# A change to a kernel

A Trainium2 kernel in Tile. Each change is traced through the code before it is run; then its result is given, and at the end why.

## The inputs

From the reference program:

~~~python
kernel_name = 'mk_gnn_resnorm_d4_gnn_r8_2e389d'
~~~

The reference program's inputs, by name, type and shape:

~~~text
x: float32 [12500, 32]
src: int32 [200000]
dst: int32 [200000]
edge_attr_10: float32 [200000, 10]
edge_attr_3: float32 [200000, 3]
edge_attr_5: float32 [200000, 5]
edge_weight: float32 [200000]
edge_weight1: float32 [200000, 1]
L0_gnn_W: float32 [6, 8, 8]
L1_gnn_lambda_max: float32 [1]
L1_gnn_cheb_W: float32 [96, 32]
L1_gnn_cheb_b: float32 [32]
L1_gnn_gat_W_src: float32 [32, 32]
L1_gnn_gat_b_src: float32 [32]
L1_gnn_gat_W_dst: float32 [32, 32]
L1_gnn_gat_b_dst: float32 [32]
L1_gnn_gat_attn: float32 [1, 32]
L2_gnn_W1: float32 [10, 16]
L2_gnn_W2: float32 [16, 896]
~~~

## The kernel

This version passes the check below. Parts that the changes do not touch are left out, as marked.

~~~python
import math
from contextlib import ExitStack, nullcontext
from types import SimpleNamespace
import concourse.bass as bass
import concourse.tile as tile
from concourse import mybir
from concourse.bass import ds
from concourse.masks import make_identity
from concourse._compat import with_exitstack
F32 = mybir.dt.float32
I32 = mybir.dt.int32
I16 = mybir.dt.int16
# ... lines 13 to 15 left out
AX = mybir.AxisListType
# ... lines 17 to 20 left out
P = 128
N, E, D, M = 12500, 200000, 32, 8
NB = -(-N // P)
NP = NB * P
TAIL = N - (NB - 1) * P
U, GT = 4, 4
C = U * GT
NTICK = -(-E // (C * P))
NT = NTICK * C
NG = NTICK * GT
EP = NT * P
W = 2
NBW = NB + W
ST, DC, CH, PITCH, BF = 68, 6144, 3072, 13, 46
# ... lines 35 to 43 left out
class Graph:
    def __init__(self, ctx, tc, a):
# ... lines 46 to 67 left out
        with tc.tile_pool(name="pre", bufs=1) as pre, \
                tc.tile_pool(name="preps", bufs=2, space=PSUM) as pps:
# ... lines 70 to 76 left out
            nc.vector.tensor_reduce(mn[:, 0, :], blk, AX.X, ALU.min)
            nc.vector.tensor_reduce(mn[:, 1, :], blk, AX.X, ALU.max)
            K = NG // 4
            mm = pre.tile([K, 8], F32, name="mm")
            for k in range(2):
                for c in range(4):
                    t = pps.tile([K, P], F32, name="t")
                    nc.tensor.transpose(t, mn[:, k, c * K:(c + 1) * K], self.ident)
                    nc.vector.tensor_reduce(mm[:, k * 4 + c:k * 4 + c + 1], t, AX.X,
# ... lines 86 to 88 left out
            for k, o in ((0, self.b0), (1, span)):
                bc = pps.tile([P, NG], F32, name="bc")
                for c in range(4):
                    nc.tensor.matmul(bc[:, c * K:(c + 1) * K],
                                     mm[:, k * 4 + c:k * 4 + c + 1].to_broadcast([K, P]),
# ... lines 94 to 96 left out
            nc.vector.tensor_reduce(widest, span, AX.X, ALU.max)
# ... lines 98 to 103 left out
    def over_edges(self, name, gathers, tiles, body, engines=(DVE,), before=None, dt=F32, unroll=2,
# ... lines 105 to 109 left out
        with tc.tile_pool(name=f"{name}_pipe", bufs=1) as pool, \
                tc.tile_pool(name=f"{name}_oh", bufs=ohbufs) as ohp, tc.For_i(0, self.rounds, 1):
# ... lines 112 to 118 left out
            def gather(pipe, s, idx):
# ... lines 120 to 125 left out
                got = [g]
                for k, (shape, source) in enumerate(tiles):
                    t = pipe.intermediate_tile(shape, source(0).dtype, name=f"in{k}")
                    nc.sync.dma_start(t, source(s))
                    got.append(t)
                return tuple(got)
            def compute(pipe, s, got):
                g, *rest = got if isinstance(got, tuple) else (got,)
# ... lines 134 to 139 left out
            tc.For_i_pipelined([load, gather, compute], 0, NTICK, 1, pool=pool, unroll=unroll,
                               staged_num_bufs=bufs)
    def begin(self, b, before=None):
        nc = self.nc
        nc.vector.tensor_copy(self.bi, b[0:1, :])
        nc.vector.scalar_tensor_tensor(
            self.rel, b[:, :, None].to_broadcast([P, NG, U]), -float(P), self.dstf,
# ... lines 147 to 149 left out
    def straight_on(self, name, table, tiles, steps, order, before=None, bufs=2):
        nc, tc, a = self.nc, self.tc, self.a
        with tc.tile_pool(name=f"{name}_ix", bufs=1) as one, \
                tc.tile_pool(name=f"{name}_rows", bufs=2) as rows:
# ... lines 154 to 157 left out
            for t in range(NTICK + len(steps)):
                for k in order:
                    if 0 <= t - 1 - k < NTICK:
                        state[t - 1 - k] = steps[k](t - 1 - k, *state[t - 1 - k])
                if t >= NTICK:
                    continue
                g = rows.tile([P, C, table.shape[1]], table.dtype, name="g", bufs=bufs)
# ... lines 165 to 168 left out
                got = [g]
                for k, (shape, source, n) in enumerate(tiles):
                    i = rows.tile(shape, source(0).dtype, name=f"in{k}", bufs=n)
                    nc.sync.dma_start(i, source(t))
                    got.append(i)
                state[t] = got
    def block(self, k, after=(), engines=(DVE,)):
# ... lines 176 to 185 left out
    def add_to_nodes(self, psum, acc, b, oh, feat, width):
        nc = self.nc
        ps = psum.tile([P, W, width], F32, name="ps")
        for h in range(W):
            for u in range(U):
                nc.tensor.matmul(ps[:, h, :], oh[:, u, h * P:(h + 1) * P], feat(u),
                                 start=(u == 0), stop=(u == U - 1))
        to = acc[:, ds(b, W), 0:width]
        return nc.vector.tensor_tensor(to, to, ps, op=ALU.add)
class Counts:
    def __init__(self, ctx, tc, a, gr, dram):
        self.nc, self.tc, self.a, self.gr = tc.nc, tc, a, gr
        self.matrix = dram.tile([NP, 1 << PITCH], BF16, name="matrix")
        self.keyrow = dram.tile([NTICK, C * P], F32, name="keyrow")
# ... lines 200 to 202 left out
    def order(self, row16):
        nc, tc, a = self.nc, self.tc, self.a
        with tc.tile_pool(name="row", bufs=1) as rp, \
                tc.tile_pool(name="rowps", bufs=1, space=PSUM) as rps:
            dst = rp.tile([NTICK, C, P], I32, name="dst")
            nc.scalar.dma_start(dst.rearrange("s c e -> s (c e)"), a["dst_row"])
            src = rp.tile([NTICK, C, P], I32, name="src")
            nc.scalar.dma_start(src.rearrange("s c e -> s (c e)"), a["src_row"])
            r16 = rp.tile([NTICK, C * P], I16, name="r16")
            nc.vector.tensor_copy(r16, dst.rearrange("s c e -> s (c e)"))
            nc.scalar.dma_start(row16[:, :], r16)
            mn = rp.tile([NTICK, C], F32, name="mn")
            mx = rp.tile([NTICK, C], F32, name="mx")
            nc.vector.tensor_reduce(mn, dst, AX.X, ALU.min)
            nc.vector.tensor_reduce(mx, dst, AX.X, ALU.max)
            key = rp.tile([NTICK, C * P], I32, name="key")
            nc.vector.tensor_single_scalar(key, dst.rearrange("s c e -> s (c e)"), KEY - 1,
                                           op=ALU.bitwise_and)
            keyf = rp.tile([NTICK, C * P], F32, name="keyf")
# ... lines 222 to 224 left out
            nx = rp.tile([NTICK, 2 * C], F32, name="nx")
            nc.vector.memset(nx, 1.0e9)
            nc.vector.tensor_copy(nx[:, 0:C], mn)
            nc.sync.dma_start(nx[0:NTICK - 1, C:], mn[1:NTICK, :])
            mxn = rp.tile([NTICK, C], F32, name="mxn")
            nc.vector.memset(mxn, 0.0)
            nc.vector.tensor_copy(mxn[:, 0:C - 1], mx[:, 1:C])
            nc.scalar.dma_start(mxn[0:NTICK - 1, C - 1:C], mx[1:NTICK, 0:1])
            tick = rp.tile([NTICK, 1], F32, name="tick")
            nc.gpsimd.iota(tick, pattern=[[0, 1]], base=0, channel_multiplier=1,
                           allow_small_or_imprecise_dtypes=True)
            of = rp.tile([NTICK, 5], F32, name="of")
# ... lines 237 to 242 left out
            bad = rp.tile([NTICK, 6, C], F32, name="bad")
# ... lines 244 to 258 left out
            sums = rp.tile([NTICK, 1], F32, name="sums")
            nc.vector.tensor_reduce(sums, bad.rearrange("s k c -> s (k c)"), AX.X, ALU.add)
            one = rp.tile([NTICK, 1], F32, name="one")
            nc.vector.memset(one, 1.0)
            ps = rps.tile([1, 1], F32, name="ps")
            nc.tensor.matmul(ps, sums, one, start=True, stop=True)
            nc.vector.tensor_tensor(self.flag, self.gr.rounds_tile, ps, op=ALU.add)
# ... lines 266 to 271 left out
    def build(self):
        nc, tc, a, gr = self.nc, self.tc, self.a, self.gr
        T0, T1 = SA * C, ST * C
        with tc.tile_pool(name="cnt", bufs=1) as one, tc.tile_pool(name="cntw", bufs=2) as work, \
                tc.tile_pool(name="cntps", bufs=1, space=PSUM) as psum:
            val = one.tile([P, T1], BF16, name="val")
            nc.vector.memset(val, 0.0)
            with tc.If(self.simple() > 0):
# ... lines 280 to 287 left out
                at = one.tile([P, T1], I32, name="at")
                nc.vector.tensor_single_scalar(at, src, PITCH, op=ALU.logical_shift_left)
                nc.vector.tensor_tensor(at, at, dst, op=ALU.bitwise_or)
# ... lines 291 to 296 left out
                nc.vector.tensor_tensor(spare, spare, lane[:, :, None].to_broadcast([P, 16, KT]),
# ... lines 298 to 308 left out
                def place(eq, others, tiles, sp):
                    k = eq.shape[1]
                    nc.vector.tensor_tensor(eq[:, :, 0], eq[:, :, 0],
                                            wgtb[:, None, :].to_broadcast([P, k, P]), op=ALU.mult)
                    n = work.tile([P, k], F32, name=f"n{others}")
                    nc.vector.tensor_reduce(n, eq[:, :, 0:1 + others].rearrange("p k o e -> p k (o e)"),
                                            AX.X, ALU.add)
                    if others:
                        seen = work.tile([P, k], F32, name="seen")
                        nc.vector.tensor_reduce(seen, eq[:, :, 2], AX.X, ALU.add)
# ... lines 319 to 324 left out
                    nc.vector.tensor_tensor(to, tiles(at), sp, op=ALU.bitwise_xor)
# ... lines 326 to 335 left out
                for b in range((T1 - T0) // KT):
# ... lines 337 to 339 left out
                    nc.sync.dma_start(row[:, lo:hi].rearrange("p k e -> p (k e)"),
                                      keys[:, (t - 1 + lo) * P:(t - 1 + hi) * P]
                                      .to_broadcast([P, (hi - lo) * P]))
# ... lines 343 to 347 left out
                    for o, k in ((1, 0), (2, 1), (0, 2)):
                        nc.vector.tensor_tensor(eq[:, :, k], row[:, o:o + KT], key[:, t:t + KT, None]
                                                .to_broadcast([P, KT, P]), op=ALU.is_equal)
# ... lines 351 to 362 left out
                    nc.scalar.dma_start(row, self.keyrow.rearrange("s (c e) -> s c e", e=P)
                                        [0:SA, c, :][None].to_broadcast([P, SA, P]))
                    eq = work.tile([P, SA, 1, P], BF16, name="eqe")
                    nc.vector.tensor_tensor(eq[:, :, 0], row, key[:, c:T0:C, None]
                                            .to_broadcast([P, SA, P]), op=ALU.is_equal)
# ... lines 368 to 381 left out
            nc.vector.tensor_reduce(most[:, 0:1], val[:, 0:T0], AX.X, ALU.max)
            nc.vector.tensor_reduce(most[:, 1:2], val[:, T0:T1], AX.X, ALU.max)
            nc.vector.scalar_tensor_tensor(most[:, 0:1], most[:, 0:1], float(C), most[:, 1:2],
                                           op0=ALU.mult, op1=ALU.max)
            ps = psum.tile([1, P], F32, name="ps")
            nc.tensor.transpose(ps, most[:, 0:1], gr.ident)
            m = one.tile([1, 1], F32, name="m")
            nc.vector.tensor_reduce(m, ps, AX.X, ALU.max)
# ... lines 390 to 393 left out
def split3(nc, pool, name, y, shape, y3=None):
# ... lines 395 to 398 left out
    nc.scalar.copy(y3[:, :, 0, :], y)
    nc.vector.tensor_tensor(r, y, y3[:, :, 0, :], op=ALU.subtract)
    nc.scalar.copy(y3[:, :, 1, :], r)
    nc.vector.tensor_tensor(y3[:, :, 2, :], r, y3[:, :, 1, :], op=ALU.subtract)
    return y3
def layernorm(tc, x, add):
    nc = tc.nc
    with tc.tile_pool(name="ln", bufs=1) as pool:
# ... lines 407 to 411 left out
        nc.vector.tensor_reduce(m, y, AX.X, ALU.add)
        nc.vector.tensor_scalar(m, m, -1.0 / D, None, op0=ALU.mult)
        nc.vector.tensor_tensor(y, y, m[:, :, None].to_broadcast([P, NB, D]), op=ALU.add)
        nc.scalar.activation(sq, y, AF.Square)
        nc.vector.tensor_reduce(v, sq, AX.X, ALU.add)
# ... lines 417 to 419 left out
        nc.vector.tensor_tensor(x, y, v[:, :, None].to_broadcast([P, NB, D]), op=ALU.mult)
# ... lines 421 to 423 left out
    to = table.rearrange("(b p) d -> p b d", p=P)
# ... lines 425 to 428 left out
def kernel_body(ctx: ExitStack, tc: tile.TileContext, a: dict, out: bass.AP):
# ... lines 430 to 436 left out
    row16 = dram.tile([NTICK, C * P], I16, name="row16")
# ... lines 438 to 442 left out
    half = NB // 2
    for lo, hi in ((0, half), (half, NB - 1)):
# ... lines 445 to 449 left out
    with tc.tile_pool(name="l0a", bufs=1) as outer:
        acc = outer.tile([P, NB, D + 1], F32, name="acc")
        with tc.tile_pool(name="l0", bufs=1) as one, tc.tile_pool(name="l0w", bufs=2) as work:
# ... lines 453 to 459 left out
            with tc.tile_pool(name="l0ps", bufs=4, space=PSUM) as psum:
# ... lines 461 to 463 left out
                def body(s, gx, sh, block, onehot):
                    counts.clear(s, zero)
                    ft = work.tile([P, C, F0], F32, name="ft")
                    f0 = gx[:, :, 0:M]
                    f1 = gx[:, :, M:].rearrange("p c (m j) -> p c j m", j=3)
                    s1 = work.tile([P, C, 5], F32, name="s1")
                    nc.scalar.copy(s1[:, :, 0:3], sh[:, :, 1:4])
                    nc.scalar.copy(s1[:, :, 3:5], sh[:, :, 1:3])
                    fx = work.tile([P, C, 5, M], F32, name="fx")
                    nc.scalar.copy(fx[:, :, 0:3, :], f1)
                    nc.scalar.copy(fx[:, :, 3:5, :], f1[:, :, 0:2, :])
                    nc.gpsimd.memset(ft[:, :, F0 - 1:F0], 1.0)
                    def prod(o, p0, p1):
                        nc.vector.tensor_tensor(o, p0, p1, op=ALU.mult)
                    def cols(t, lo, n):
                        return t[:, :, lo:lo + n][:, :, :, None].to_broadcast([P, C, n, M])
                    def view(lo):
                        return ft[:, :, lo:lo + 3 * M].rearrange("p c (k m) -> p c k m", m=M)
                    prod(ft[:, :, 0:D], gx, sh[:, :, 0:1].to_broadcast([P, C, D]))
                    prod(view(32), f0[:, :, None, :].to_broadcast([P, C, 3, M]), cols(s1, 0, 3))
                    t3 = work.tile([P, C, M, 3], F32, name="t3")
                    prod(t3.rearrange("p c m j -> p c j m"), fx[:, :, 0:3, :], cols(s1, 0, 3))
                    nc.vector.tensor_reduce(ft[:, :, 56:64], t3, AX.X, ALU.add)
                    ta = work.tile([P, C, 3, M], F32, name="ta")
                    tb = work.tile([P, C, 3, M], F32, name="tb")
# ... lines 489 to 492 left out
                    for lo, step, k in ((1, 2, 1), (2, 4, 0), (5, 2, 3)):
                        nc.scalar.copy(a9[:, :, lo:lo + step + 1:step],
                                       sh[:, :, 4 + k:5 + k].to_broadcast([P, C, 2]))
                    nc.scalar.mul(a9[:, :, 4:5], sh[:, :, 6:7], 2 * S3)
                    for at, op in ((0, ALU.subtract), (8, ALU.add)):
                        nc.vector.scalar_tensor_tensor(a9[:, :, at:at + 1], sh[:, :, 6:7], -S3,
                                                       sh[:, :, 8:9], op0=ALU.mult, op1=op)
                    tc_ = work.tile([P, C, 3, M], F32, name="tc")
                    for j in range(3):
                        o = (ta, tb, tc_)[j]
                        prod(o, fx[:, :, j:j + 1, :].to_broadcast([P, C, 3, M]), cols(a9, 3 * j, 3))
                    nc.vector.tensor_tensor(ta, ta, tb, op=ALU.add)
                    nc.vector.tensor_tensor(view(88), ta, tc_, op=ALU.add)
                    for q in range(GT):
                        b, oh = block(q), onehot(q)
                        ps = psum.tile([F0, W * P], F32, name="psT")
                        for u in range(U):
                            nc.tensor.matmul(ps, ft[:, q * U + u, :], oh[:, u, :], start=(u == 0),
                                             stop=(u == U - 1))
                        to = accT[:, ds(b * P, W * P)]
                        done.append(nc.vector.tensor_tensor(to, to, ps, op=ALU.add))
                def sh(s):
                    return a["sh"][ds(s, 1)].rearrange("o p c k -> p (o c) k")
                with tc.If(counts.simple() > 0) as way:
                    done.clear()
                    with tc.tile_pool(name="l0oh", bufs=3) as ohp:
# ... lines 519 to 525 left out
            with tc.tile_pool(name="l0ps2", bufs=2, space=PSUM) as psum:
                per = 14
                for b in range(0, NB, per):
                    ps = psum.tile([P, per, D + 1], F32, name="pn")
                    for k in range(per):
                        nc.tensor.matmul(ps[:, k, :], accT[:, (b + k) * P:(b + k + 1) * P], wbig,
                                         start=True, stop=True)
                    nc.scalar.copy(acc[:, b:b + per, :], ps)
# ... lines 534 to 541 left out
    def sums(name, table, y3, t):
        with tc.If(counts.good > 0) as way:
            with tc.tile_pool(name=f"{name}f", bufs=1) as one, \
                    tc.tile_pool(name=f"{name}g", bufs=4) as rows, \
                    tc.tile_pool(name=f"{name}m", bufs=4) as mats, \
                    tc.tile_pool(name=f"{name}o", bufs=3) as ohp, \
                    tc.tile_pool(name=f"{name}d", bufs=1, space=PSUM) as psd, \
                    tc.tile_pool(name=f"{name}p", bufs=2, space=PSUM) as psum:
                src = one.tile([P, (NTICK - ST) * C], I32, name="src")
                nc.sync.dma_start(src, a["src_col"][:, ST * C:])
                nc.vector.tensor_copy(gr.bi, gr.b0[0:1, :])
                nc.vector.scalar_tensor_tensor(
                    gr.rel, gr.b0[:, :, None].to_broadcast([P, NG, U]), -float(P), gr.dstf,
# ... lines 555 to 562 left out
                def dense(h, b):
# ... lines 564 to 573 left out
                    for j in range(nj):
                        nc.scalar.copy(accT[:, j * 512:(j + 1) * 512], banks[j])
                    per = 12
                    for k in range(0, CH // P, per):
                        pt = psum.tile([P, per, D], F32, name="pt", tag="ps")
# ... lines 579 to 581 left out
                        nc.scalar.copy(t[:, h * (CH // P) + k:h * (CH // P) + k + per, :], pt)
                done, ends = 0, []
                for s in range(ST, NTICK):
                    g = rows.tile([P, C, 3 * D], BF16, name="g")
                    for c in range(C):
                        at = (s - ST) * C + c
                        nc.gpsimd.indirect_dma_start(
                            out=g[:, c, :], out_offset=None, in_=table[:, :],
                            in_offset=bass.IndirectOffsetOnAxis(ap=src[:, at:at + 1], axis=0))
                    until = len(units) * (s - ST + 1) // (NTICK - ST)
# ... lines 592 to 611 left out
        with way.Else():
            with tc.tile_pool(name=f"{name}s", bufs=1) as one, \
                    tc.tile_pool(name=f"{name}ps", bufs=4, space=PSUM) as psum:
# ... lines 615 to 623 left out
    with tc.tile_pool(name="l1", bufs=1) as one, ExitStack() as after:
# ... lines 625 to 631 left out
        nc.sync.dma_start(bch, a["cheb_b"][None, :].to_broadcast([P, D]))
        bsd = one.tile([P, 2, D], F32, name="bsd")
        nc.sync.dma_start(bsd[:, 0, :], a["gat_b_src"][None, :].to_broadcast([P, D]))
        nc.sync.dma_start(bsd[:, 1, :], a["gat_b_dst"][None, :].to_broadcast([P, D]))
        attn = one.tile([P, D], F32, name="attn")
        nc.sync.dma_start(attn, a["gat_attn"].to_broadcast([P, D]))
        lam = one.tile([P, 1], F32, name="lam")
        nc.sync.dma_start(lam, a["lambda_max"][None, :].to_broadcast([P, 1]))
# ... lines 640 to 644 left out
        with tc.tile_pool(name="cheb", bufs=1) as cp:
            X = cp.tile([P, NB, 3 * D], F32, name="X")
            t = cp.tile([P, NB, D], F32, name="t")
            y3 = cp.tile([P, NB, 3, D], BF16, name="y3")
            dinv_b = dinv[:, :, None].to_broadcast([P, NB, D])
            for layer in range(2):
                nc.scalar.copy(X[:, :, 0:D], x if layer == 0 else h)
                for k in range(2):
                    xk = X[:, :, k * D:(k + 1) * D]
                    xn = X[:, :, (k + 1) * D:(k + 2) * D]
                    nc.vector.tensor_tensor(t, xk, dinv_b, op=ALU.mult)
                    table = tables3[2 * layer + k]
                    with tc.tile_pool(name=f"sp{layer}{k}", bufs=1) as sp:
                        store_table(nc, table, split3(nc, sp, "y", t, (NB, D), y3))
                    sums(f"c{layer}{k}", table, y3, t)
                    nc.vector.tensor_tensor(t, t, dinv_b, op=ALU.mult)
                    nc.scalar.activation(xn, xk, AF.Copy, scale=re[:, 2 * k + 1:2 * k + 2])
                    nc.vector.scalar_tensor_tensor(xn, t, re[:, 2 * k:2 * k + 1], xn, op0=ALU.mult,
                                                   op1=ALU.add)
                    if k == 1:
                        nc.vector.tensor_tensor(xn, xn, X[:, :, 0:D], op=ALU.subtract)
                with tc.tile_pool(name=f"mm{layer}", bufs=3) as work, \
                        tc.tile_pool(name=f"mmps{layer}", bufs=2, space=PSUM) as psum:
                    for b in range(0, NB, 4):
                        n = min(4, NB - b)
                        pt = psum.tile([3 * D, 4, P], F32, name="pt")
                        for k in range(n):
                            nc.tensor.transpose(pt[:, k, :], X[:, b + k, :], ident)
                        xt = work.tile([3 * D, 4, P], F32, name="xt")
                        nc.scalar.copy(xt[:, :n, :], pt[:, :n, :])
# ... lines 675 to 677 left out
                        nc.vector.tensor_tensor(h[:, b:b + n, :], po[:, :n, :],
                                                bch[:, None, :].to_broadcast([P, n, D]), op=ALU.add)
# ... lines 680 to 683 left out
        with tc.tile_pool(name="gmm", bufs=3) as work, \
                tc.tile_pool(name="gmmps", bufs=2, space=PSUM) as psum:
            fs = work.tile([P, NB, D], F32, name="fs", bufs=1)
            fd = work.tile([P, NB, D], F32, name="fd", bufs=1)
            for b in range(0, NB, 4):
# ... lines 689 to 693 left out
                nc.scalar.copy(xt[:, :n, :], pt[:, :n, :])
# ... lines 695 to 698 left out
                for k, o in ((0, fs), (1, fd)):
                    nc.vector.tensor_tensor(o[:, b:b + n, :], po[:, :n, k, :],
                                            bsd[:, k:k + 1, :].to_broadcast([P, n, D]), op=ALU.add)
# ... lines 702 to 710 left out
        with tc.tile_pool(name="selp", bufs=1) as sp:
# ... lines 712 to 714 left out
            nc.vector.tensor_copy(sel, m[:, :, None].to_broadcast([3 * C, C, P]))
# ... lines 716 to 719 left out
        def attend(name, over, deep):
            with tc.tile_pool(name=f"{name}w", bufs=2) as work, \
                    tc.tile_pool(name=f"{name}o", bufs=deep) as keep, \
                    tc.tile_pool(name=f"{name}pr", bufs=2, space=PSUM) as psr, \
                    tc.tile_pool(name=f"{name}pp", bufs=1, space=PSUM) as psp:
                last = []
                def prep(s, gx, row):
                    oht = keep.tile([P, GT, W, U * P], BF16, name="oht")
                    pf = work.tile([P, C, 3, D], F32, name="pf", bufs=1)
                    for q in range(GT):
# ... lines 730 to 734 left out
                        ps = psp.tile([P, U, 3 * D], F32, name="pf")
                        for u in range(U):
                            for w in range(W):
                                i = nc.tensor.matmul(
                                    ps[:, u, :], oht[:, q, w, u * P:(u + 1) * P],
# ... lines 740 to 742 left out
                        nc.scalar.copy(pf[:, q * U:(q + 1) * U],
                                       ps.rearrange("p u (k d) -> p u k d", k=3))
# ... lines 745 to 749 left out
                    nc.vector.tensor_tensor(z, z, attn[:, None, :].to_broadcast([P, C, D]), op=ALU.mult)
                    lg = keep.tile([P, 1, C], F32, name="lg")
                    nc.vector.tensor_reduce(lg[:, 0, :], z, AX.X, ALU.add)
# ... lines 753 to 756 left out
                    nc.scalar.copy(lt, pt)
                    return gx, oht, lg, lt
                def main(s, gx, oht, lg, lt):
                    mo = work.tile([P, GT * W, 1], F32, name="mo")
                    mw = work.tile([P, GT * W, 1], F32, name="mw")
                    for q in range(GT):
                        pr = psr.tile([P, U * P], F32, name="pr")
                        for u in range(U):
                            i = nc.tensor.matmul(pr[:, u * P:(u + 1) * P], sel[:, q * U + u, :], lt,
# ... lines 766 to 771 left out
                        for w in range(W):
                            k = q * W + w
                            junk = work.tile([P, U * P], BF16, name="junk")
                            nc.vector.tensor_tensor_reduce(junk, pen[:, w, :], pr, 1.0, mo[:, k, :],
# ... lines 776 to 779 left out
                def post(s, gx, oht, lg, mo, mw):
# ... lines 781 to 790 left out
                    nc.vector.tensor_reduce(lm, pm, AX.X, ALU.add)
                    nc.vector.tensor_tensor(lm, lg[:, 0, :], lm, op=ALU.subtract)
                    nc.vector.tensor_scalar(lm, lm, 0.0, None, op0=ALU.min)
                    ft = work.tile([P, C, D + 1], F32, name="ft", bufs=1)
                    nc.scalar.activation(ft[:, :, D], lm, AF.Exp)
                    i = nc.vector.tensor_tensor(ft[:, :, 0:D], gx,
                                                ft[:, :, D:D + 1].to_broadcast([P, C, D]), op=ALU.mult)
                    f3 = split3(nc, work, "ft", ft, (C, D + 1))
                    for q in range(GT):
# ... lines 800 to 805 left out
                        nc.scalar.copy(oh, po)
                        b = gr.block(s * GT + q, [i])
                        ps = psp.tile([P, W, 3 * (D + 1)], F32, name="ps", bufs=2)
                        for w in range(W):
                            for u in range(U):
                                nc.tensor.matmul(ps[:, w, :], oh[:, u, w * P:(w + 1) * P],
                                                 f3[:, q * U + u].rearrange("p k d -> p (k d)"),
                                                 start=(u == 0), stop=(u == U - 1))
                        for w in range(W):
                            to = acc3[:, ds(b + w, 1), :].rearrange("p o f -> p (o f)")
                            nc.vector.scalar_tensor_tensor(to, to, mo[:, q * W + w, :], ps[:, w, :],
                                                           op0=ALU.mult, op1=ALU.add)
                over(prep, main, post)
        def rows_of(t):
            return row16[ds(t, 1), :].to_broadcast([P, C * P])
# ... lines 821 to 834 left out
        nc.vector.tensor_tensor(h, acc3[:, 0:NB, 0:D], den[:, :, None].to_broadcast([P, NB, D]),
# ... lines 836 to 839 left out
    with tc.tile_pool(name="l2a", bufs=1) as outer:
        acc3 = outer.tile([P, NBW, 3 * D], F32, name="acc3")
        nc.vector.memset(acc3, 0.0)
        with tc.tile_pool(name="l2", bufs=1) as one:
            ch = math.sqrt(2.0) / math.sqrt(10.0) / math.sqrt(16.0)
            vd = PW_V * INV_SQRT3 * ch
            ve = PW_V * math.sqrt(1.5) * ch
            R = P // U
            w1 = one.tile([U * 10, U, R], F32, name="w1")
            nc.vector.memset(w1, 0.0)
            wz = one.tile([P, 24, 16], F32, name="wz")
            wv = one.tile([P, 8, 16], F32, name="wv")
            with tc.tile_pool(name="w2p", bufs=1) as wp:
                scl = wp.tile([P, 3], F32, name="scl")
                nc.sync.dma_start(scl, a["w2_scale"])
                rv = wp.tile([P, 2, 8, 16], F32, name="rv")
                nc.vector.memset(rv, 0.0)
                for u in range(U):
                    nc.sync.dma_start(w1[u * 10:(u + 1) * 10, u, 0:16], a["W1"])
                    for e in range(2):
                        for k, r in enumerate(((0, 2, 4), (1, 3, 6))[e]):
                            nc.sync.dma_start(wz[u * R + e * 16:u * R + (e + 1) * 16,
                                                 k * 8:(k + 1) * 8, :], a["W2i"][:, r])
                        nc.scalar.dma_start(rv[u * R:u * R + 16, e], a["W2"][:, 5 + e])
                for k in range(3):
                    wk = wz[:, k * 8:(k + 1) * 8, :]
                    nc.vector.tensor_scalar(wk, wk, scl[:, k:k + 1], None, op0=ALU.mult)
                nc.vector.tensor_scalar(wv, rv[:, 0], vd, None, op0=ALU.mult)
                nc.vector.scalar_tensor_tensor(wv, rv[:, 1], -ve / 3.0, wv, op0=ALU.mult, op1=ALU.add)
            wzf = wz.rearrange("p o c -> p (o c)")
            wvf = wv.rearrange("p o i -> p (o i)")
            w1f = w1.rearrange("p u c -> p (u c)")
            xd3 = one.tile([P, NBW, 3, D], BF16, name="xd3")
            nc.vector.memset(xd3[:, NB:, :, :], 0.0)
            with tc.tile_pool(name="nv", bufs=1) as np_:
                split3(nc, np_, "xd", x, (NB, D), xd3[:, 0:NB])
                nv = np_.tile([P, NT, 3], F32, name="nv")
                nc.sync.dma_start(nv, a["vec_col"])
                nn = np_.tile([P, NT, 4], F32, name="nn")
                r = np_.tile([P, NT], F32, name="r")
                nc.scalar.dma_start(r, a["norm_col"])
                nc.vector.tensor_scalar(nn[:, :, 3], r, TANH_GAIN, None, op0=ALU.mult)
                sq = np_.tile([P, NT, 3], F32, name="sq")
                nc.scalar.activation(sq, nv, AF.Square)
                nc.vector.tensor_reduce(r, sq, AX.X, ALU.add)
                nc.scalar.activation(r, r, AF.Sqrt)
                nc.vector.reciprocal(r, r)
                nc.vector.tensor_tensor(nn[:, :, 0:3], nv, r[:, :, None].to_broadcast([P, NT, 3]),
                                        op=ALU.mult)
                nc.sync.dma_start(normal[:, :], nn.rearrange("p t j -> p (t j)"))
            ncol = one.tile([P, NG, W], F32, name="ncol")
            ncolf = ncol.rearrange("p g w -> p (g w)")
            def before(bcur):
                for w in range(W):
                    nc.vector.tensor_scalar(ncol[:, :, w], bcur, float(P), gr.pw[:, w:w + 1],
                                            op0=ALU.mult, op1=ALU.add)
            class Gated:
                def __init__(self, ctx, name):
                    self.work = ctx.enter_context(tc.tile_pool(name=f"{name}w", bufs=2))
                    self.work1 = ctx.enter_context(tc.tile_pool(name=f"{name}v", bufs=1))
                    self.ohp = ctx.enter_context(tc.tile_pool(name=f"{name}oh", bufs=3 * GT))
                    self.psw = ctx.enter_context(tc.tile_pool(name=f"{name}pw", bufs=2, space=PSUM))
                    self.psp = ctx.enter_context(tc.tile_pool(name=f"{name}pp", bufs=1, space=PSUM))
# ... lines 903 to 912 stand in the diff
                    for w in range(W):
                        nc.vector.tensor_scalar(
                            t.oht[q][:, w, :], t.row[:, q * U * P:(q + 1) * U * P],
                            ncolf[:, ds((t.s * GT + q) * W + w, 1)], None, op0=ALU.is_equal)
                def own(self, t, q):
                    b = gr.block(t.s * GT + q, (), (PE,))
                    ps = self.psp.tile([P, U, 3 * D], F32, name="pd")
                    for u in range(U):
                        for w in range(W):
# ... lines 922 to 931 stand in the diff
                            nc.tensor.transpose(po[:, u, w * P:(w + 1) * P],
# ... lines 933 to 944 stand in the diff
                    elif part == 1:
                        nc.scalar.copy(t.xk[:, :, :, e, :], xv.rearrange("p c m j -> p c j m"))
                    else:
                        nc.vector.tensor_tensor(t.pr[:, :, e], xv, t.n[:, :, None, 0:3]
                                                .to_broadcast([P, C, M, 3]), op=ALU.mult)
                def along(self, t):
                    nc.vector.tensor_reduce(t.z[:, :, 16:32], t.pr.rearrange("p c e m j -> p c (e m) j"),
                                            AX.X, ALU.add)
                def turn(self, t):
                    t.zT = self.work.tile([P, GT, P], F32, name="zT")
                    pt = self.psp.tile([P, GT, P], F32, name="pt")
                    for q in range(GT):
                        nc.tensor.transpose(pt[:, q, :],
                                            t.z[:, q * U:(q + 1) * U, :].rearrange("p u i -> p (u i)"),
                                            ident)
                    nc.scalar.copy(t.zT, pt)
                def hidden_rows(self, t):
                    t.hT = self.work.tile([P, GT, P], F32, name="hT")
                    pt = self.psp.tile([P, GT, P], F32, name="pt")
                    nc.tensor.matmul(pt.rearrange("p q e -> p (q e)"), w1f,
                                     t.emb.rearrange("p q e -> p (q e)"), start=True, stop=True)
                    nc.scalar.activation(t.hT, pt, AF.Relu)
                def hidden(self, t):
                    t.h = self.work.tile([P, GT, U, R], F32, name="h")
                    pt = self.psp.tile([P, GT, P], F32, name="pt")
                    for q in range(GT):
                        nc.tensor.matmul(pt[:, q, :], t.emb[:, q, :], w1f, start=True, stop=True)
                    nc.scalar.activation(t.h.rearrange("p q u c -> p q (u c)"), pt, AF.Relu)
                def weights(self, t, i):
                    q, v = i // 2, i % 2 * 2
                    if i == 0:
                        t.r = self.work.tile([P, C, 48], F32, name="r")
                    t.pw[i] = pw = self.psw.tile([P, 2, 512], F32, name="pw")
                    for k in range(2):
                        rows = slice((v + k) * R, (v + k + 1) * R)
                        nc.tensor.matmul(pw[:, k, 0:384], t.zT[rows, q, :], wzf[rows, :],
                                         start=True, stop=True)
                    for k in range(2):
                        rows = slice((v + k) * R, (v + k + 1) * R)
                        nc.tensor.matmul(pw[:, k, 384:512], t.hT[rows, q, :], wvf[rows, :],
                                         start=True, stop=True)
                def times_h(self, t, i):
                    q, v = i // 2, i % 2 * 2
                    t.p[i] = self.work.tile([P, 2, 48, 16], F32, name="p")
                    nc.vector.tensor_tensor(
                        t.p[i][:, :, 0:24, :], t.pw[i][:, :, 0:384].rearrange("p k (o c) -> p k o c", c=16),
# ... lines 991 to 1012 stand in the diff
                    nc.vector.tensor_tensor(fv, fv, t.r[:, :, 24:48].rearrange("p c (k o) -> p c o k", k=3),
# ... lines 1014 to 1020 stand in the diff
                        nc.scalar.copy(t.f3[:, :, 0, :], t.ft)
                    elif k == 1:
                        t.fr = self.work1.tile([P, C, D], F32, name="fr")
                        nc.vector.tensor_tensor(t.fr, t.ft, t.f3[:, :, 0, :], op=ALU.subtract)
                    elif k == 2:
                        nc.scalar.copy(t.f3[:, :, 1, :], t.fr)
                    else:
                        nc.vector.tensor_tensor(t.f3[:, :, 2, :], t.fr, t.f3[:, :, 1, :], op=ALU.subtract)
                def sums(self, t, half):
                    t.ps = self.psp.tile([P, 2, W, 3 * D], F32, name="ps")
                    for k in range(2):
                        q = 2 * half + k
                        for w in range(W):
                            for u in range(U):
                                nc.tensor.matmul(t.ps[:, k, w, :], t.oh[q][:, u, w * P:(w + 1) * P],
                                                 t.f3[:, q * U + u].rearrange("p k d -> p (k d)"),
                                                 start=(u == 0), stop=(u == U - 1))
                def add(self, t, q):
                    to = acc3[:, ds(gr.block(t.s * GT + q), W), :]
                    nc.vector.tensor_tensor(to, to, t.ps[:, q % 2], op=ALU.add)
            PAIRS = C // 2
            def loads(t):
                return (row16[ds(t, 1), :].to_broadcast([P, C * P]),
                        a["emb"][ds(t, 1)].rearrange("o k q e -> k (o q) e"),
                        normal[:, ds(t * (C * 4), C * 4)].rearrange("p (c j) -> p c j", j=4))
            shapes = ([P, C * P], [U * 10, GT, P], [P, C, 4])
            def looped(do):
                def body(s, g, rest, block, onehot):
                    t = do.start(s, g[:, :, 0, :], *rest)
# ... lines 1050 to 1057 stand in the diff
                    do.along(t)
                    do.turn(t)
                    do.hidden_rows(t)
                    do.hidden(t)
# ... lines 1062 to 1068 stand in the diff
                    for k in range(4):
                        do.part(t, k)
                    for half in range(2):
                        do.sums(t, half)
                        for k in range(2):
                            do.add(t, 2 * half + k)
                gr.over_edges("l2g", [tables[1]],
                              [(shapes[k], lambda t, k=k: loads(t)[k]) for k in range(3)],
                              body, before=before, dt=BF16, unroll=2)
            def straight(do):
                with tc.tile_pool(name="l2ix", bufs=1) as ixp, tc.tile_pool(name="l2in", bufs=2) as inp:
                    src = ixp.tile([P, NT], I32, name="src")
                    nc.sync.dma_start(src, a["src_col"])
                    gr.begin(gr.b0, before)
                    ticks, got = {}, {}
                    def call(s, what, *args):
# ... lines 1085 to 1099 stand in the diff
                            if new < NTICK:
                                g = inp.tile([P, C, D], F32, name="g")
                                got[new] = [g]
                                for k in range(3):
                                    o = inp.tile(shapes[k], loads(0)[k].dtype, name=f"in{k}",
# ... lines 1105 to 1128 stand in the diff
                straight(Gated(arm, "l2s"))
            with way.Else(), ExitStack() as arm:
                looped(Gated(arm, "l2l"))
        for k in (1, 2):
            nc.vector.tensor_tensor(acc3[:, :, 0:D], acc3[:, :, 0:D],
                                    acc3[:, :, k * D:(k + 1) * D], op=ALU.add)
        layernorm(tc, x, acc3[:, 0:NB, 0:D])
    with tc.tile_pool(name="l3s", bufs=1) as one:
        t = one.tile([P, NB, D], F32, name="t")
        y3 = one.tile([P, NB, 3, D], BF16, name="y3")
        with tc.tile_pool(name="sp3", bufs=1) as sp:
            store_table(nc, tables3[4], split3(nc, sp, "y", x, (NB, D), y3))
        sums("l3", tables3[4], y3, t)
        layernorm(tc, x, t)
    nc.sync.dma_start(out[0:(NB - 1) * P, :].rearrange("(b p) d -> p b d", p=P), x[:, :NB - 1, :])
    nc.sync.dma_start(out[(NB - 1) * P:N, :], x[:TAIL, NB - 1, :])
def _layout(i):
    import numpy as np
    def edges(v, pad):
        v = np.asarray(v)
        return np.concatenate([v, np.full((EP - E, *v.shape[1:]), pad, v.dtype)])
    def columns(v):
        return np.ascontiguousarray(v.reshape(NT, P, *v.shape[1:]).swapaxes(0, 1))
    def ticks(v):
        return np.ascontiguousarray(v.reshape(NTICK, C, P, *v.shape[1:]).swapaxes(1, 2))
    src, dst = edges(i["src"], 0), edges(i["dst"], NP - 1)
    vec = edges(i["edge_attr_3"], 1)
    w = np.asarray(i["L0_gnn_W"])
    w0 = np.zeros((F0, D + 1), w.dtype)
    scale = np.ones((F0, 1), w.dtype)
    w0[0:8, 0:8] = w[0]
    w0[56:64, 0:8] = w[3]
    for k in range(3):
        w0[8 + k:32:3, 8 + k:32:3] = w[1]
        for lo, c in ((32, 2), (64, 4), (88, 5)):
            w0[lo + 8 * k:lo + 8 * k + 8, 8 + k:32:3] = w[c]
    w0[F0 - 1, D] = 1
    scale[8:64] = S3
    scale[64:88] = S6
    scale[88:112] = S10
    w2 = np.asarray(i["L2_gnn_W2"]).reshape(16, 7, 16, 8)
    ch = math.sqrt(2.0) / math.sqrt(10.0) / math.sqrt(16.0)
    w2_scale = np.zeros((U, 2, 16, 3), w.dtype)
    w2_scale[:, 0, :, 0:2] = PW_S * ch
    w2_scale[:, 1, :, 0:2] = PW_S * INV_SQRT3 * math.sqrt(3.0) * ch
    w2_scale[:, 0, :, 2] = PW_V * INV_SQRT3 * math.sqrt(3.0) * ch
    w2_scale[:, 1, :, 2] = PW_V * math.sqrt(1.5) * ch
    w2_scale = w2_scale.reshape(P, 3)
    return {
        "x": np.ascontiguousarray(i["x"]),
        "ends": np.ascontiguousarray(np.stack([ticks(src), ticks(dst)], 1).swapaxes(1, 2)),
        "dst_col": columns(dst),
        "src_col": columns(src),
        "dst_row": dst.reshape(NTICK, C * P),
        "src_row": src.reshape(NTICK, C * P),
        "sh": ticks(np.concatenate([edges(i["edge_weight1"], 0), vec, edges(i["edge_attr_5"], 0)], 1)),
        "vec_col": columns(vec),
        "norm_col": columns(edges(i["edge_weight"], 0)),
        "emb": np.ascontiguousarray(edges(i["edge_attr_10"], 0).reshape(NTICK, GT, U, P, 10)
                                    .transpose(0, 2, 4, 1, 3).reshape(NTICK, U * 10, GT, P)),
        "w0": w0,
# ... lines 1190 to 1216 left out
~~~

## The check

Each version is built for the chip and then run in the instruction-level simulator with its race detector on. The run must end, and the outputs must be finite and agree with the reference within bounds. A version can fail by a data race, a semaphore race, a deadlock, NaN or inf, wrong values, a read of memory that it has not written, or a refusal by the build. The simulator fills memory that was never written with NaN and refuses most reads of bytes that still belong to an earlier tile. Tile gives a tile its slot at its first write; tiles of one tag take their slots in the order in which the code first writes them, while other ready work may be reordered; a deadlock over slots is found when the kernel is built.

## Change 1, to the kernel above

~~~diff
--- before.py
+++ after.py
@@ -903,10 +903,6 @@
                 def start(self, s, g, row, emb, n):
                     t = SimpleNamespace(s=s, g=g, row=row, emb=emb, n=n, oht=[None] * GT, oh=[None] * GT,
                                         pw=[None] * PAIRS, p=[None] * PAIRS, vs=[None] * PAIRS)
-                    t.xe = self.work1.tile([P, C, D], F32, name="xe")
-                    t.z = self.work1.tile([P, C, 32], F32, name="z")
-                    t.xk = self.work.tile([P, C, 3, 2, M], F32, name="xk")
-                    t.pr = self.work1.tile([P, C, 2, M, 3], F32, name="pr")
                     return t
                 def nodes(self, t, q):
                     t.oht[q] = self.work.tile([P, W, U * P], BF16, name="oht", bufs=3)
@@ -922,10 +918,7 @@
                             nc.tensor.matmul(ps[:, u, :], t.oht[q][:, w, u * P:(u + 1) * P],
                                              xd3[:, ds(b + w, 1)].rearrange("p o k d -> p (o k d)"),
                                              start=(w == 0), stop=(w == W - 1))
-                    if q % 2 == 0:
-                        t.xd = self.work1.tile([P, 2 * U, 3, D], F32, name="xd")
-                    at = (q % 2) * U
-                    nc.scalar.copy(t.xd[:, at:at + U], ps.rearrange("p u (k d) -> p u k d", k=3))
+                    t.pd = ps
                     po = self.psp.tile([P, U, W * P], BF16, name="po")
                     for u in range(U):
                         for w in range(W):
@@ -933,12 +926,17 @@
                                                 t.oht[q][:, w, u * P:(u + 1) * P], gr.identb)
                     t.oh[q] = self.ohp.tile([P, U, W * P], BF16, name="oh")
                     nc.scalar.copy(t.oh[q], po)
-                def rows(self, t, half):
-                    o = t.xe[:, half * 2 * U:(half + 1) * 2 * U, :]
-                    nc.vector.tensor_tensor(o, t.xd[:, :, 0, :], t.xd[:, :, 1, :], op=ALU.add)
-                    nc.vector.tensor_tensor(o, o, t.xd[:, :, 2, :], op=ALU.add)
+                def rows(self, t, q):
+                    if q == 0:
+                        t.xe = self.work1.tile([P, C, D], F32, name="xe")
+                    nc.vector.tensor_reduce(t.xe[:, q * U:(q + 1) * U, :],
+                                            t.pd.rearrange("p u (k d) -> p u d k", k=3), AX.X, ALU.add)
                 def split(self, t, e, part):
                     of = (t.g, t.xe)[e]
+                    if (e, part) == (0, 0):
+                        t.z = self.work1.tile([P, C, 32], F32, name="z")
+                        t.xk = self.work.tile([P, C, 3, 2, M], F32, name="xk")
+                        t.pr = self.work1.tile([P, C, 2, M, 3], F32, name="pr")
                     xv = of[:, :, M:].rearrange("p c (m j) -> p c m j", j=3)
                     if part == 0:
                         nc.scalar.copy(t.z[:, :, e * M:(e + 1) * M], of[:, :, 0:M])
@@ -991,22 +989,22 @@
                         t.h[:, q, v:v + 2, None, 0:16].to_broadcast([P, 2, 24, 16]), op=ALU.mult)
                     t.vs[i] = self.work.tile([P, 2, 128], F32, name="vs")
                     nc.scalar.copy(t.vs[i], t.pw[i][:, :, 384:512])
-                def times_x(self, t, i):
-                    for k in range(2):
-                        nc.gpsimd.tensor_tensor(
-                            t.p[i][:, k, 24:48, :].rearrange("p (k o) i -> p k o i", k=3),
-                            t.vs[i][:, k].rearrange("p (o i) -> p o i", i=16)[:, None]
-                            .to_broadcast([P, 3, 8, 16]),
-                            t.xk[:, 2 * i + k].rearrange("p k e m -> p k (e m)")[:, :, None, :]
-                            .to_broadcast([P, 3, 8, 16]), op=ALU.mult)
+                def times_x(self, t, i, k):
+                    nc.gpsimd.tensor_tensor(
+                        t.p[i][:, k, 24:48, :].rearrange("p (k o) i -> p k o i", k=3),
+                        t.vs[i][:, k].rearrange("p (o i) -> p o i", i=16)[:, None].to_broadcast([P, 3, 8, 16]),
+                        t.xk[:, 2 * i + k].rearrange("p k e m -> p k (e m)")[:, :, None, :]
+                        .to_broadcast([P, 3, 8, 16]), op=ALU.mult)
                 def add_up(self, t, i):
                     nc.vector.tensor_reduce(t.r[:, 2 * i:2 * i + 2, :], t.p[i], AX.X, ALU.add)
                 def tanh(self, t):
                     t.th = self.work1.tile([P, C, 16], F32, name="th")
                     nc.scalar.activation(t.th, t.r[:, :, 0:16], AF.Tanh)
+                def features(self, t):
                     t.ft = self.work1.tile([P, C, D], F32, name="ft")
+                    nc.vector.tensor_tensor(t.th, t.th, t.n[:, :, 3:4].to_broadcast([P, C, 2 * M]),
+                                            op=ALU.mult)
                     nc.scalar.copy(t.ft[:, :, 0:M], t.th[:, :, 0:M])
-                def features(self, t):
                     fv = t.ft[:, :, M:].rearrange("p c (o k) -> p c o k", k=3)
                     nc.vector.tensor_tensor(fv, t.r[:, :, 16:24, None].to_broadcast([P, C, M, 3]),
                                             t.n[:, :, None, 0:3].to_broadcast([P, C, M, 3]), op=ALU.mult)
@@ -1014,7 +1012,6 @@
                                             op=ALU.add)
                     nc.vector.tensor_tensor(fv, fv, t.th[:, :, M:, None].to_broadcast([P, C, M, 3]),
                                             op=ALU.mult)
-                    nc.vector.tensor_tensor(t.ft, t.ft, t.n[:, :, 3:4].to_broadcast([P, C, D]), op=ALU.mult)
                 def part(self, t, k):
                     if k == 0:
                         t.f3 = self.work1.tile([P, C, 3, D], BF16, name="f3")
@@ -1050,8 +1047,7 @@
                     for q in range(GT):
                         do.nodes(t, q)
                         do.own(t, q)
-                        if q % 2:
-                            do.rows(t, q // 2)
+                        do.rows(t, q)
                     for e in range(2):
                         for k in range(3):
                             do.split(t, e, k)
@@ -1062,7 +1058,8 @@
                     for i in range(PAIRS):
                         do.weights(t, i)
                         do.times_h(t, i)
-                        do.times_x(t, i)
+                        for k in range(2):
+                            do.times_x(t, i, k)
                         do.add_up(t, i)
                     do.tanh(t)
                     do.features(t)
@@ -1085,15 +1082,18 @@
                         if 0 <= s < NTICK:
                             getattr(do, what)(ticks[s], *args)
                     beside = (
-                        ((1, "nodes", 0), (1, "hidden_rows"), (-1, "tanh"), (-2, "add", 2), (-2, "add", 3)),
-                        ((-1, "features"), (1, "own", 0), (1, "nodes", 1)),
-                        ((-1, "part", 0), (1, "own", 1), (1, "nodes", 2), (1, "split", 0, 2)),
-                        ((1, "split", 0, 0), (-1, "part", 1), (1, "rows", 0), (1, "own", 2), (1, "nodes", 3)),
-                        ((-1, "part", 2), (1, "split", 0, 1), (1, "own", 3)),
-                        ((-1, "part", 3), (1, "hidden"), (1, "rows", 1)),
-                        ((1, "split", 1, 2), (1, "along"), (1, "split", 1, 0), (1, "split", 1, 1),
-                         (-1, "sums", 0)),
-                        ((1, "turn"), (-1, "add", 0), (-1, "add", 1), (-1, "sums", 1)))
+                        (((-1, "tanh"),), ((1, "own", 0), (1, "nodes", 1), (1, "rows", 0), (-2, "add", 2),
+                                           (-2, "add", 3), (1, "hidden_rows"))),
+                        (((-1, "features"),), ((1, "own", 1), (1, "nodes", 2), (1, "rows", 1))),
+                        (((1, "split", 0, 0), (-1, "part", 0), (1, "split", 0, 2)),
+                         ((1, "own", 2), (1, "nodes", 3), (1, "rows", 2))),
+                        (((-1, "part", 1), (-1, "part", 2)),
+                         ((1, "own", 3), (1, "split", 0, 1), (1, "rows", 3))),
+                        (((-1, "part", 3), (1, "split", 1, 2)),
+                         ((1, "split", 1, 0), (1, "split", 1, 1), (1, "hidden"), (1, "along"))),
+                        ((), ((-1, "sums", 0),)),
+                        ((), ((1, "turn"), (-1, "add", 0), (-1, "add", 1))),
+                        ((), ((-1, "sums", 1), (2, "nodes", 0))))
                     with tc.manual_schedule():
                         for s in range(-2, NTICK + 2):
                             new = s + 2
@@ -1105,24 +1105,26 @@
                                                  bufs=(2, 2, 4)[k])
                                     nc.sync.dma_start(o, loads(new)[k])
                                     got[new].append(o)
-                            if 0 <= s + 1 < NTICK:
-                                ticks[s + 1] = do.start(s + 1, *got.pop(s + 1))
+                                ticks[new] = do.start(new, *got.pop(new))
                             for i in range(PAIRS):
                                 if i + 1 < PAIRS:
                                     call(s, "weights", i + 1)
                                 call(s, "times_h", i)
-                                if new < NTICK:
-                                    for c in (2 * i, 2 * i + 1):
+                                for k in range(2):
+                                    if new < NTICK:
+                                        c = 2 * i + k
                                         at = new * C + c
                                         nc.gpsimd.indirect_dma_start(
                                             out=g[:, c, :], out_offset=None, in_=tables[1][:, :],
                                             in_offset=bass.IndirectOffsetOnAxis(ap=src[:, at:at + 1], axis=0))
-                                call(s, "times_x", i)
+                                    call(s, "times_x", i, k)
+                                for d, what, *args in beside[i][0]:
+                                    call(s + d, what, *args)
                                 if i:
                                     call(s, "add_up", i - 1)
                                 else:
                                     call(s - 1, "add_up", PAIRS - 1)
-                                for d, what, *args in beside[i]:
+                                for d, what, *args in beside[i][1]:
                                     call(s + d, what, *args)
                             call(s + 1, "weights", 0)
             with tc.If(counts.good > 0) as way, ExitStack() as arm:
~~~

### Trace

Step 1. Hunks in order.
- `start`: the tiles xe, z, xk and pr are no longer created here.
- `own`: drops xd and its ScalarE copies; keeps the PSUM tile as `t.pd` (tag "pd", one buffer).
- `rows(q)`: one `tensor_reduce` per quarter from PSUM into `t.xe`; xe is created at q == 0. `split`: z, xk, pr are created at (0, 0).
- `times_x`: one half k per call. `tanh`/`features`: ft moves to `features`; the n factor multiplies `th` there, not ft at the end.
- `looped`: rows after every own; times_x twice per pair.
- `beside`: each entry becomes two tuples. Tuple [0] is called before `add_up`, tuple [1] after it. (2, "nodes", 0) is new.
- Straight loop: `do.start(new, ...)` is called at load time; gathers are interleaved with times_x halves.

Step 2. Is the reduce in `rows` legal? `t.pd` is [P, 4, 96] fp32, 1536 bytes, one bank. The view "p u d k" has shape [P, 4, 32, 3]; AX.X takes k of 3, so the output is [P, 4, 32], which matches `t.xe[:, q * U:(q + 1) * U, :]`. VectorE may read PSUM, and this is its single tensor input. It adds three terms per element, as the two old adds did. Legal and equal in meaning.

Step 3. Is pd, with one buffer, released before the next own? Straight order for tick s+1: own 0, nodes 1, rows 0 at i=0; own 1, nodes 2, rows 1 at i=1; own 2, nodes 3, rows 2 at i=2; own 3, split 0 1, rows 3 at i=3. Each rows precedes the next own, and `t.pd` is rebound only by that own. In `looped`, `do.own(t, q)` is followed directly by `do.rows(t, q)`. No cycle over this slot.

Step 4. Are the late-created tiles there before use? The first split in the straight order is (1, "split", 0, 0) at i=2, ahead of split 0 2 in the same tuple and split 0 1 at i=3. So z, xk and pr exist. xe starts at rows 0. Splits with e=1 come at i=4, after rows 3. `along` ends tuple i=4, after split 0 2 and split 1 2 have both filled pr; `turn` at i=6 has z complete (halves 0:16 from part 0 of both e, 16:32 from `along`). Single buffer z: tick s's z is last read by turn in iteration s-1 at i=6, before the next split 0 0. xk has two buffers: tick s+1 takes tick s-1's slot at i=3 of iteration s, and tick s-1's last times_x was in iteration s-1. All of these close.

Step 5. Are inputs and one-hots held long enough with (2, "nodes", 0)? In iteration s, `ticks[new]` exists from the start with new = s+2, so at s=-2 tick 0 is known. Row has 2 buffers: tick s+2 takes tick s's slot, last read by nodes 3 at i=2 of iteration s-1. emb has 2: last read by hidden at i=4 of s-1. n has 4: tick s-2's n is last read by features in s-1. oht with three buffers is created in order 0, 1, 2, 3, at most two live at once. oh with 12: tick s-2's copies are last read by sums 1 at i=7 of s-1, before own at i=0. The ends close as well: at s = NTICK the guard `0 <= s < NTICK` skips missing ticks.

Step 6. ps with one buffer: sums 0 at i=5, adds 0 and 1 at i=6, sums 1 at i=7, adds 2 and 3 at i=0 of the next iteration, then sums 0 at i=5 again. The range up to NTICK+1 reaches (-2, "add", 3) for tick NTICK-1. Ordered.

Step 7. Does the arithmetic of the gate survive? Old: ft = [th0, fv*th1] * n3. New: th *= n3 over 2*M = 16 columns, which is all of th, then the copy and fv*th1. The value is the same up to rounding. `features` at i=1 follows tanh at i=0; part 0 at i=2 follows features.

Step 8. Does tanh find r complete? `tanh` reads `t.r[:, :, 0:16]`, that is all C = 16 rows of r. The writer is `add_up`, `t.r[:, 2 * i:2 * i + 2, :]`, for i in 0..7 (PAIRS = 8). In iteration s, add_up(s, i-1) runs at i = 1..7, so rows 0..13 of tick s are written inside iteration s. Rows 14 and 15 come from `call(s - 1, "add_up", PAIRS - 1)` at i=0 of the next iteration.

Order of calls at i=0 in the new loop: weights 1, times_h 0, times_x 0 twice, then `for d, what, *args in beside[i][0]`, then `if i: ... else: call(s - 1, "add_up", PAIRS - 1)`, then `beside[i][1]`. `beside[0][0]` is `((-1, "tanh"),)`. So tanh(s-1) is issued before add_up(s-1, 7). In the removed lines the add_up call stood before the whole `beside[i]` loop, so tanh followed it.

Step 9. First trips by hand. s = 0: tick 0 gets add_up 0..6; at i=0, tick -1 is skipped for both calls. s = 1, i = 0: tanh(0) reads r of tick 0 rows 0..15, with rows 14 and 15 unwritten under this tile; then add_up(0, 7) writes them. Middle trip s = 5: tanh(4) reads rows 14..15 of a two-buffer slot in which tick 2's values last stood. Last: s = NTICK does the same to tick NTICK-1. Could dependency tracking repair this? Tile orders by the traced program: a read followed by a write is a write-after-read, so add_up waits for tanh, not the reverse. `tc.manual_schedule()` surrounds the loop and gives no reason for a swap. Nothing else writes rows 14..15 of r: only `add_up` names it as output, and there is no memset.

Step 10. Does any path escape? `looped` runs the last add_up before `do.tanh(t)`, so it is sound, but `straight` is the arm under `counts.good > 0`. The lines that set `good` are left out; the straight arm is the one tuned here and is plainly meant for the usual input.

Step 11. How does it surface? The r slot sits in the arm's "l2sw" pool, on bytes either never written (NaN) or owned by an earlier tile from pools already closed. The first bad access is the tanh ACTIVATE at tick 0. A refusal of that read comes before any value is compared. It is not a data race, since the read and the later write are ordered.

Step 12. Remaining places: times_x per half reads `t.vs[i][:, k]`, written by times_h before both halves; GpSimd operands are all SBUF. add_up(i-1) follows times_x(i-1). No further fault. Ranking: the early tanh is certain on every schedule of the straight arm and is met first, so the forecast is a read of bytes not yet written under their tile.

Verdict before the run: it reads memory that it has not written, or goes out of bounds (chance of passing: 3 in 100).

### Result

The version read memory that it had not written, or went out of bounds.

~~~text
RuntimeError: Attempt to read data for sbuf tensor r_96623 (id: 6956) accessed memory that's potentially conflicting with
  - nv_96300 (line 876, id: 6926)
~~~

## Trying a fix

Steps 8, 9 and 11 hold. r_96623 is the `t.r` tile read by tanh before add_up 7 writes rows 14 and 15, on bytes last held by nv_96300 of the closed pool "nv". The call must follow `call(s - 1, "add_up", PAIRS - 1)`, so it moves to the second tuple.

~~~diff
--- before.py
+++ after.py
@@ -1083,5 +1083,5 @@
                             getattr(do, what)(ticks[s], *args)
                     beside = (
-                        (((-1, "tanh"),), ((1, "own", 0), (1, "nodes", 1), (1, "rows", 0), (-2, "add", 2),
+                        ((), ((-1, "tanh"), (1, "own", 0), (1, "nodes", 1), (1, "rows", 0), (-2, "add", 2),
                                            (-2, "add", 3), (1, "hidden_rows"))),
                         (((-1, "features"),), ((1, "own", 1), (1, "nodes", 2), (1, "rows", 1))),
~~~

At i=0, `add_up` 7 of tick s-1 now precedes tanh, so all 16 rows of r are written when it reads them. `features` still follows at i=1, and the r slot is not taken again before `weights` 0 at the end of the iteration. No tile or byte is added. The recounted slots of p, vs, pw, oht, oh and pd close; a second fault hidden by the early stop is the remaining risk. Chance of passing: 92 in 100.

The patched version passed the check.

The pass confirms the order of `tanh` after `add_up` 7 and shows no second fault that the early stop had hidden; the patched version was not run on a chip. It cures the fault: the only order added is the one the data need, and every other entry of the change stays. What it gives up is `tanh` ahead of `add_up`, so `beside[0][0]` is now empty. The printed code shows no other place to mend.

## Why change 1 failed

The deciding rule, from the code's order and the stated check, is that most reads of a tile are refused unless the bytes that they read were first written under that tile. Before the change, the `add_up` call stood ahead of the whole `beside[i]` loop, which protected this read. On a chip (not run) `add_up` would wait behind the earlier read, so each tick's last two rows would pass through Tanh with leftover bytes: harm follows from the code.

The trace in hindsight. Step 8 decided it, by comparing the call order at i = 0 with the removed lines, and step 9 ran it for tick 0. Step 11 left open whether the bytes were never written or another tile's; the message settles it as the latter. Step 10 rested on left-out lines, those that set `good`, and guessed that the straight arm is reached. The message does not name the arm, but `looped` finishes `add_up` before `do.tanh(t)`, so the straight arm is likely the one that failed. The patched version passed with that one call moved, which agrees with step 12's finding of no further fault.

To carry over. When a software-pipelined schedule is split into calls before and after a step, check each moved reader against the last writer of its tile, above all a writer that spills into the next iteration, such as `add_up` 7 here.
